# Overlapping the end of the projection phase with the start of the attention phase, with fewer set-up DMAs

A Trainium2 kernel in raw Bass, reviewed for correctness before it was run.

## The reference

~~~python
import numpy as np
import jax
import jax.numpy as jnp
def _softmax(x, axis=-1):
    return jax.nn.softmax(x, axis=axis)
def _gelu(x):
    return jax.nn.gelu(x, approximate=True)
def _silu(x):
    return jax.nn.silu(x)
def _sigmoid(x):
    return jax.nn.sigmoid(x)
def _layernorm(x, axis=-1, eps=1e-05):
    m = jnp.mean(x, axis=axis, keepdims=True)
    v = jnp.var(x, axis=axis, keepdims=True)
    return (x - m) / jnp.sqrt(v + eps)
def _scatter_add(tgt, idx, src, axis=0):
    return tgt.at[idx].add(src)
def _segment_sum(src, seg, n):
    return jax.ops.segment_sum(src, seg, n)
kernel_name = 'mk_seq_preln_d1_jaxref_r4_6c3fa7'
def setup_inputs(seed: int=0):
    np.random.seed(seed)
    _w = jnp.asarray
    def _L0_attn_setup():
        import jax, jax.numpy as jnp
        import numpy as np
        WIDTH = 256
        NUM_HEADS = 16
        HEAD_DIM = WIDTH // NUM_HEADS
        WINDOW = 64
        BATCH = 2
        SEQ = 512
        _MIN_LOGITS_VALUE = -1e+30
        key = jax.random.key(seed)
        ks = jax.random.split(key, 6)
        std = 1.0 / np.sqrt(WIDTH)
        x = jax.random.normal(ks[0], (BATCH, SEQ, WIDTH), dtype=jnp.float32)
        Wq = jax.random.normal(ks[1], (WIDTH, WIDTH), dtype=jnp.float32) * std
        Wk = jax.random.normal(ks[2], (HEAD_DIM, WIDTH), dtype=jnp.float32) * std
        Wv = jax.random.normal(ks[3], (HEAD_DIM, WIDTH), dtype=jnp.float32) * std
        Wf = jax.random.normal(ks[4], (WIDTH, WIDTH), dtype=jnp.float32) * std
        bf = jnp.zeros((WIDTH,), dtype=jnp.float32)
        return {'x': x, 'Wq': Wq, 'Wk': Wk, 'Wv': Wv, 'Wf': Wf, 'bf': bf}
    _L0_attn_in = _L0_attn_setup()
    def _L0_ffn_setup():
        import jax, jax.numpy as jnp
        import numpy as np
        ALPHA = 1.0
        key = jax.random.key(seed)
        ks = jax.random.split(key, 7)
        B, S, IN, OUT = (8, 2048, 256, 256)
        RANK, DDIM, UDIM = (4, 100, 50)
        return {'hidden_states': jax.random.normal(ks[0], (B, S, IN), dtype=jnp.float32), 'W': jax.random.normal(ks[1], (OUT, IN), dtype=jnp.float32) * 0.02, 'b': jax.random.normal(ks[2], (OUT,), dtype=jnp.float32) * 0.02, 'lora_down': jax.random.normal(ks[3], (RANK, DDIM), dtype=jnp.float32) * 0.1, 'lora_up': jax.random.normal(ks[4], (UDIM, RANK), dtype=jnp.float32) * 0.1, 'down_aux': jax.random.normal(ks[5], (DDIM, IN), dtype=jnp.float32) * 0.03, 'up_aux': jax.random.normal(ks[6], (OUT, UDIM), dtype=jnp.float32) * 0.03}
    _L0_ffn_in = _L0_ffn_setup()
    _d = {'L0_attn_x': _L0_attn_in['x'], 'L0_attn_Wq': _L0_attn_in['Wq'], 'L0_attn_Wk': _L0_attn_in['Wk'], 'L0_attn_Wv': _L0_attn_in['Wv'], 'L0_attn_Wf': _L0_attn_in['Wf'], 'L0_attn_bf': _L0_attn_in['bf'], 'L0_ffn_W': _L0_ffn_in['W'], 'L0_ffn_b': _L0_ffn_in['b'], 'L0_ffn_lora_down': _L0_ffn_in['lora_down'], 'L0_ffn_lora_up': _L0_ffn_in['lora_up'], 'L0_ffn_down_aux': _L0_ffn_in['down_aux'], 'L0_ffn_up_aux': _L0_ffn_in['up_aux']}
    _x0 = _d['L0_attn_x']
    _d['L0_attn_x'] = jax.random.normal(jax.random.fold_in(jax.random.key(seed), 1), (4, 2048, 256), dtype=_x0.dtype)
    del _x0
    return _d
def reference(L0_attn_x, L0_attn_Wq, L0_attn_Wk, L0_attn_Wv, L0_attn_Wf, L0_attn_bf, L0_ffn_W, L0_ffn_b, L0_ffn_lora_down, L0_ffn_lora_up, L0_ffn_down_aux, L0_ffn_up_aux):
    def _L0_attn_ref(x, Wq, Wk, Wv, Wf, bf):
        import jax, jax.numpy as jnp
        import numpy as np
        WIDTH = 256
        NUM_HEADS = 16
        HEAD_DIM = WIDTH // NUM_HEADS
        WINDOW = 64
        BATCH = 2
        SEQ = 512
        _MIN_LOGITS_VALUE = -1e+30
        b, t, _ = x.shape
        q = (x @ Wq.T).reshape(b, t, NUM_HEADS, HEAD_DIM)
        k = x @ Wk.T
        v = x @ Wv.T
        scale = 1.0 / np.sqrt(HEAD_DIM)
        logits = jnp.einsum('btnh,bsh->bnts', q, k) * scale
        pos = jnp.arange(t)
        mask = jnp.abs(pos[:, None] - pos[None, :]) <= WINDOW
        masked = jnp.where(mask[None, None, :, :], logits, _MIN_LOGITS_VALUE)
        probs = jax.nn.softmax(masked.astype(jnp.float32), axis=-1).astype(logits.dtype)
        out = jnp.einsum('bnts,bsh->btnh', probs, v).reshape(b, t, WIDTH)
        return out @ Wf.T + bf
    def _L0_ffn_ref(hidden_states, W, b, lora_down, lora_up, down_aux, up_aux):
        import jax, jax.numpy as jnp
        import numpy as np
        ALPHA = 1.0
        lilora_weight = up_aux @ (lora_up @ (lora_down @ down_aux))
        base = jnp.einsum('bsi,oi->bso', hidden_states, W) + b
        delta = jnp.einsum('bsi,oi->bso', hidden_states, lilora_weight)
        return base + ALPHA * delta
    x = L0_attn_x
    x = x + _L0_attn_ref(_layernorm(x, axis=-1), L0_attn_Wq, L0_attn_Wk, L0_attn_Wv, L0_attn_Wf, L0_attn_bf)
    x = x + _L0_ffn_ref(_layernorm(x, axis=-1), L0_ffn_W, L0_ffn_b, L0_ffn_lora_down, L0_ffn_lora_up, L0_ffn_down_aux, L0_ffn_up_aux)
    return x
_drawn_inputs = setup_inputs
def setup_inputs(seed=0):
    import zlib
    import numpy as np
    out = dict(_drawn_inputs(seed))
    spreads = {'L0_attn_bf': (0.0, 0.1)}
    factors = {'L0_ffn_b': 2.966,
     'L0_ffn_lora_down': 3.012,
     'L0_ffn_lora_up': 3.366,
     'L0_ffn_down_aux': 3.17,
     'L0_ffn_up_aux': 3.12}
    for name, (base, spread) in spreads.items():
        noise = np.random.default_rng([zlib.crc32(name.encode()), seed]).standard_normal(out[name].shape)
        drawn = base * np.exp(spread * noise) if base else spread * noise
        out[name] = jnp.asarray(drawn.astype(out[name].dtype))
    for name, factor in factors.items():
        out[name] = (out[name] * factor).astype(out[name].dtype)
    return out
~~~

## The kernel before

This version passed the check below.

~~~python
from contextlib import ExitStack
import concourse.bass as bass
from concourse import mybir
F32 = mybir.dt.float32
BF16 = mybir.dt.bfloat16
ALU = mybir.AluOpType
ACT = mybir.ActivationFunctionType
AX = mybir.AxisListType
P = 128
BATCH, SEQ, WIDTH = 4, 2048, 256
HEADS, HD = 16, 16
WINDOW = 64
TOKENS = BATCH * SEQ
TILE = 512
TILES = TOKENS // TILE
TJ = TILE // P
BLOCKS = TOKENS // P
BPS = SEQ // P
GQ = 32
GROUPS = P // GQ
GWIN = GQ + 2 * WINDOW
KWIN = P + 2 * WINDOW
LP = SEQ + 2 * WINDOW
VW = 32
KV = 2 * HD
PARTS = 3
KROWS = 6 * HD
KEDGE = KROWS + 1
KALL = KEDGE + PARTS
KSTORE = PARTS * HD + KALL - KROWS
FC = WIDTH // P
RING = 4
UNITS = 2 * GROUPS
STU = GROUPS + 1
NEG = -1.0e30
EPS = 1e-5
SCALE = HD ** -0.5
DDIM, UDIM, RANK = 100, 50, 4
S_DMAS = PARTS + TJ
K_DMAS = 3
Q_DMAS = 6
def wait(engine, semaphore, value):
    if isinstance(value, int) and value <= 0:
        return
    engine.wait_ge(semaphore, value)
def there(i, n):
    return not isinstance(i, int) or 0 <= i < n
def seen(count):
    return min(count, BLOCKS) if isinstance(count, int) else count
def build(nc, x, wq_t, wkv_t, wf_t, bf_rows, wffn_t, b_rows, down_t, up_t, down_aux, up_aux_t,
          edge_rows, onehot, corners, rem_mask, onehot_cols, ident, ident_b, out):
    q_scr = nc.dram_tensor("q_scratch", (PARTS, WIDTH, TOKENS), BF16, kind="Internal").ap()
    k_scr = nc.dram_tensor("k_scratch", (KSTORE, BATCH * LP), BF16, kind="Internal").ap()
    v_scr = nc.dram_tensor("v_scratch", (BATCH * LP, VW), F32, kind="Internal").ap()
    ctx = ExitStack()
    with ctx:
        def sb(name, shape, dt=F32):
            return ctx.enter_context(nc.sbuf_tensor(name, shape, dt))
        def sem(name):
            return ctx.enter_context(nc.semaphore(name))
        wq = sb("wq", [P, FC, WIDTH])
        wkv = sb("wkv", [P, FC, KV])
        wf = sb("wf", [P, FC, WIDTH])
        bf_bc = sb("bf_bc", [P, WIDTH])
        b_bc = sb("b_bc", [P, WIDTH])
        wffn = sb("wffn", [P, FC, WIDTH])
        weff = sb("weff", [P, FC, WIDTH])
        downT = sb("downT", [DDIM, RANK])
        upT = sb("upT", [RANK, UDIM])
        daux = sb("daux", [DDIM, WIDTH])
        uauxT = sb("uauxT", [UDIM, WIDTH])
        low1 = sb("low1", [RANK, WIDTH])
        low2 = sb("low2", [UDIM, WIDTH])
        hot = sb("hot", [GQ, P], BF16)
        corner = sb("corner", [GQ, 2, 2, GQ], BF16)
        remm = sb("remm", [GQ, P], BF16)
        hotc = sb("hotc", [GQ, HEADS * GQ], BF16)
        idf = sb("idf", [P, P])
        idb = sb("idb", [P, P], BF16)
        tick = sb("tick", [1, 1])
        ptick = sb("ptick", [1, GROUPS])
        neghalf = sb("neghalf", [P, TJ])
        bdmask = sb("bdmask", [P, GROUPS, VW])
        zero = sb("zero", [P, P])
        xt = sb("xt", [P, 2, TJ, WIDTH])
        st1 = sb("st1", [P, TJ, 6])
        mv1 = sb("mv1", [P, TJ, 2])
        ve1 = sb("ve1", [P, TJ])
        rs1 = sb("rs1", [P, TJ])
        xn = sb("xn", [P, 2, TJ, WIDTH])
        xnT = sb("xnT", [P, 2, FC, TILE])
        qp = sb("qp", [P, 2, PARTS, FC, TILE], BF16)
        qr = sb("qr", [P, FC, TILE])
        kvS = sb("kvS", [P, P])
        kp = sb("kp", [P, 2, PARTS, P], BF16)
        kr = sb("kr", [P, P])
        vn = sb("vn", [P, 2, TJ, VW])
        qin = sb("qin", [KROWS, 2, HEADS, 2 * P], BF16)
        qs = sb("qs", [KALL, RING, GROUPS, HEADS, GQ], BF16)
        ks = sb("ks", [KALL, RING, KWIN], BF16)
        vm = sb("vm", [P, RING, GROUPS + 1, VW])
        vbd = sb("vbd", [P, 2, GROUPS, VW])
        xr = sb("xr", [P, RING, WIDTH])
        mx = sb("mx", [P, 2, 16])
        mp = sb("mp", [P, P // 16, 16], BF16)
        mr = sb("mr", [P, 2, 16])
        mt = sb("mt", [PARTS * 16, 2, P], BF16)
        pm = sb("pm", [P, 2, GROUPS, HEADS * GQ])
        pr = sb("pr", [P, 2, HEADS * GQ])
        ot = sb("ot", [P, HEADS, VW])
        rden = sb("rden", [P, HEADS])
        on = sb("on", [P, WIDTH])
        onT = sb("onT", [P, FC, P])
        x2 = sb("x2", [P, WIDTH])
        st2 = sb("st2", [P, 6])
        mv2 = sb("mv2", [P, 2])
        ve2 = sb("ve2", [P, 1])
        rs2 = sb("rs2", [P, 1])
        x2n = sb("x2n", [P, WIDTH])
        x2nT = sb("x2nT", [P, FC, P])
        x2b = sb("x2b", [P, WIDTH])
        ob = sb("ob", [P, 4, WIDTH])
        bank = [ctx.enter_context(nc.psum_tensor(f"bank{i}", [P, 512], F32)) for i in range(5)]
        qbank = ctx.enter_context(nc.psum_tensor("qbank", [P, FC, 512], F32))
        b7 = ctx.enter_context(nc.psum_tensor("bank7", [P, 512], F32))
        sbank, tbank, pvbank, xtbank, trbank, dbank = bank[0:2], bank[2:4], bank[4], qbank[:, 0], qbank[:, 1], b7
        s_early = sem("s_early")
        s_const = sem("s_const")
        s_set = sem("s_set")
        s_zero = sem("s_zero")
        s_halo = sem("s_halo")
        s_low = sem("s_low")
        s_lowc = sem("s_lowc")
        s_weff = sem("s_weff")
        s_x1 = [sem(f"s_x1_{i}") for i in range(2)]
        s_st1, s_mv1, s_ve1, s_rs1, s_xn = (sem(n) for n in ("s_st1", "s_mv1", "s_ve1", "s_rs1", "s_xn"))
        s_tr1, s_xnT, s_q, s_kv, s_vt = (sem(n) for n in ("s_tr1", "s_xnT", "s_q", "s_kv", "s_vt"))
        s_q1, s_qr, s_q2, s_q3 = (sem(n) for n in ("s_q1", "s_qr", "s_q2", "s_q3"))
        s_kvs, s_k1, s_kr, s_k2, s_k3, s_vn = (sem(n) for n in ("s_kvs", "s_k1", "s_kr", "s_k2", "s_k3", "s_vn"))
        s_stq = [sem(f"s_stq{i}") for i in range(2)]
        s_stv = [sem(f"s_stv{i}") for i in range(2)]
        s_qin = [sem(f"s_qin{i}") for i in range(2)]
        s_qs = sem("s_qs")
        s_k = [sem(f"s_k_{i}") for i in range(RING)]
        s_v = [sem(f"s_v{i}") for i in range(RING)]
        s_xin = [sem(f"s_xin{i}") for i in range(RING // 2)]
        s_m = [sem(f"s_m{i}") for i in range(RING)]
        s_out = [sem(f"s_out{i}") for i in range(2)]
        s_sc, s_mx, s_mp1, s_mr1, s_mp2, s_mr2, s_mp = (sem(n) for n in (
            "s_sc", "s_mx", "s_mp1", "s_mr1", "s_mp2", "s_mr2", "s_mp"))
        s_mtp, s_mt = sem("s_mtp"), sem("s_mt")
        s_stp, s_ex, s_sel, s_vbd = (sem(n) for n in ("s_stp", "s_ex", "s_sel", "s_vbd"))
        s_pv, s_ot, s_rd, s_on = (sem(n) for n in ("s_pv", "s_ot", "s_rd", "s_on"))
        s_ntp, s_onT, s_wf, s_xb, s_x2, s_st2, s_mv2, s_ve2, s_rs2 = (sem(n) for n in (
            "s_ntp", "s_onT", "s_wf", "s_xb", "s_x2", "s_st2", "s_mv2", "s_ve2", "s_rs2"))
        s_x2n, s_xtp, s_x2nT, s_ffn, s_x2b, s_ob = (sem(n) for n in (
            "s_x2n", "s_xtp", "s_x2nT", "s_ffn", "s_x2b", "s_ob"))
        consts = [
            (idf[:], ident), (wkv[:], wkv_t.rearrange("(c p) n -> p c n", p=P)),
            (wq[:], wq_t.rearrange("(c p) n -> p c n", p=P)),
            (wf[:], wf_t.rearrange("(c p) n -> p c n", p=P)), (wffn[:], wffn_t.rearrange("(c p) n -> p c n", p=P)),
            (bf_bc[:], bf_rows), (b_bc[:], b_rows), (downT[:], down_t), (upT[:], up_t), (daux[:], down_aux),
            (uauxT[:], up_aux_t), (hot[:], onehot), (corner[:], corners), (remm[:], rem_mask),
            (hotc[:], onehot_cols), (idb[:], ident_b),
        ]
        EARLY = 3
        block = ctx.enter_context(nc.Block())
        def p1_loop(engine, step, end=TILES + 1):
            for s in range(-2, 4):
                step(s, s % 2)
            with engine.Fori(2, TILES // 2 - 2) as i:
                for u in range(2):
                    step(2 * i + u, u)
            for s in range(TILES - 4, end):
                step(s, s % 2)
        def p2_loop(engine, step):
            for n in range(-1, 8):
                step(n, n % 4)
            with engine.Fori(2, BLOCKS // 4 - 1) as t:
                for u in range(4):
                    step(4 * t + u, u)
            for n in range(BLOCKS - 4, BLOCKS + 5):
                step(n, n % 4)
        @block.sync
        def _(sp):
            def load_x(ld, par):
                sp.dma_start(xt[:, par], x[bass.ds(ld * TILE, TILE), :].rearrange("(j p) f -> p j f", p=P)
                             ).then_inc(s_x1[par], 16)
            load_x(0, 0)
            for dst, src in consts[:EARLY]:
                sp.dma_start(dst, src).then_inc(s_early, 16)
            load_x(1, 1)
            for dst, src in consts[EARLY:]:
                sp.dma_start(dst, src).then_inc(s_const, 16)
            sp.wait_ge(s_zero, 1)
            sp.dma_start(k_scr[PARTS * HD:KSTORE, :], edge_rows).then_inc(s_halo, 16)
            n_halo = 16
            for b in range(BATCH):
                for at in (b * LP, b * LP + WINDOW + SEQ):
                    sp.dma_start(k_scr[0:PARTS * HD, at:at + WINDOW], zero[0:PARTS * HD, 0:WINDOW // 2].bitcast(BF16)
                                 ).then_inc(s_halo, 16)
                    sp.dma_start(v_scr[at:at + WINDOW, :], zero[0:WINDOW, 0:VW]).then_inc(s_halo, 16)
                    n_halo += 32
            def p1(s, par):
                ld, pj, vt = s + 4, s, s - 1
                if there(ld, TILES):
                    wait(sp, s_xn, ld - 1)
                    load_x(ld, par)
                if there(pj, TILES):
                    wait(sp, s_q3, FC * (pj + 1))
                    for a in range(PARTS):
                        sp.dma_start(q_scr[a, :, bass.ds(pj * TILE, TILE)].rearrange("(c p) t -> p c t", p=P),
                                     qp[:, par, a]).then_inc(s_stq[par], 16)
                    wait(sp, s_k3, pj + 1)
                    at = pj * TILE + (pj // 4) * (LP - SEQ) + WINDOW
                    for j in range(TJ):
                        sp.dma_start(k_scr[0:PARTS * HD, bass.ds(at + j * P, P)].rearrange("(a d) t -> d a t", d=HD),
                                     kp[j * KV:j * KV + HD, par]).then_inc(s_stq[par], 16)
                if there(vt, TILES):
                    wait(sp, s_vn, vt + 1)
                    at = vt * TILE + (vt // 4) * (LP - SEQ) + WINDOW
                    sp.dma_start(v_scr[bass.ds(at, TILE), :].rearrange("(j p) c -> p j c", p=P),
                                 vn[:, 1 - par]).then_inc(s_stv[1 - par], 16)
            def p2(n, u):
                a, vb, xb_, m, e = n, n - 1, n - 2, n - 2, n - 5
                if u % 2 == 0 and there(a, BLOCKS):
                    wait(sp, s_qs, GROUPS * (a - 2))
                    row = 0
                    for part, copies in ((0, 3), (1, 2), (2, 1)):
                        for _ in range(copies):
                            sp.dma_start(qin[row:row + HD, u // 2],
                                         q_scr[part, :, bass.ds(a * P, 2 * P)].rearrange("(h d) t -> d h t", d=HD)
                                         ).then_inc(s_qin[u // 2], 16)
                            row += HD
                if there(a, BLOCKS):
                    wait(sp, s_stp, STU * (a - 3))
                    sl = u
                    at = a * P + (a // BPS) * (LP - SEQ)
                    for row, k_row, rows in ((0, 0, 3 * HD), (3 * HD, HD, 2 * HD), (5 * HD, 2 * HD, KSTORE - 2 * HD)):
                        sp.dma_start(ks[row:row + rows, sl], k_scr[k_row:k_row + rows, bass.ds(at, KWIN)]
                                     ).then_inc(s_k[sl], 16)
                if there(vb, BLOCKS):
                    sl = (u - 1) % 4
                    wait(sp, s_pv, vb - 3)
                    at = vb * P + (vb // BPS) * (LP - SEQ)
                    row = v_scr[bass.ds(at, P), :]
                    sp.dma_start(vm[:, sl], bass.AP(row.tensor, row.offset, [[VW, P], [GQ * VW, GROUPS + 1], [1, VW]])
                                 ).then_inc(s_v[sl], 16)
                if u % 2 == 0 and there(xb_, BLOCKS):
                    sl = (u - 2) % 4
                    wait(sp, s_x2, xb_ - 2)
                    sp.dma_start(xr[:, sl:sl + 2], x[bass.ds(xb_ * P, 2 * P), :].rearrange(
                        "(i p) f -> p i f", p=P)).then_inc(s_xin[sl // 2], 16)
                if there(m, BLOCKS):
                    sl = (u - 2) % 4
                    wait(sp, s_mt, m + 1)
                    sp.dma_start(qs[KEDGE:KALL, sl].rearrange("o g h q -> o (g h q)"), mt[:, u % 2]
                                 ).then_inc(s_m[sl], 16)
                if u % 2 == 0 and there(e, BLOCKS):
                    sl = (u - 6) % 4
                    wait(sp, s_ob, e + 1)
                    sp.dma_start(out[bass.ds((e - 1) * P, 2 * P), :].rearrange("(i p) f -> p i f", p=P),
                                 ob[:, sl:sl + 2]).then_inc(s_out[sl // 2], 16)
            p1_loop(sp, p1, TILES - 1)
            sp.wait_ge(s_halo, n_halo)
            sp.wait_ge(s_set, 2)
            sp.wait_ge(s_stq[0], S_DMAS * 16)
            sp.wait_ge(s_stv[0], 16)
            for n in range(2):
                p2(n, n % 4)
            for s in range(TILES - 1, TILES + 1):
                p1(s, s % 2)
            for par in range(2):
                sp.wait_ge(s_stq[par], S_DMAS * 16 * TILES // 2)
                sp.wait_ge(s_stv[par], 16 * TILES // 2)
            for n in range(2, 8):
                p2(n, n % 4)
            with sp.Fori(2, BLOCKS // 4) as t:
                for u in range(4):
                    p2(4 * t + u, u)
            for n in range(BLOCKS, BLOCKS + 5):
                p2(n, n % 4)
            for par in range(2):
                sp.wait_ge(s_out[par], 16 * BLOCKS // 4)
        @block.tensor
        def _(pe):
            pe.wait_ge(s_early, 16 * EARLY)
            def p1(s, par):
                tr, pj, vt = s + 1, s, s - 1
                def q(h):
                    if there(pj, TILES):
                        wait(pe, s_qr, FC * (pj - 1) + h + 1)
                        for c in range(FC):
                            mm = pe.matmul(qbank[:, h], wq[:, c, h * P:(h + 1) * P], xnT[:, par, c],
                                           start=(c == 0), stop=(c == FC - 1))
                        mm.then_inc(s_q, 1)
                if there(vt, TILES):
                    wait(pe, s_kvs, vt + 1)
                    wait(pe, s_vn, vt)
                    pe.transpose(bank[3][:, 0:P], kvS[:], idf[:]).then_inc(s_vt, 1)
                if there(pj, TILES):
                    wait(pe, s_xnT, (pj + 1) * FC)
                    wait(pe, s_kvs, pj)
                    for c in range(FC):
                        for j in range(TJ):
                            mm = pe.matmul(bank[2][j * KV:(j + 1) * KV, 0:P], wkv[:, c],
                                           xnT[:, par, c, j * P:(j + 1) * P], start=(c == 0), stop=(c == FC - 1),
                                           skip_group_check=True)
                    mm.then_inc(s_kv, 1)
                q(0)
                if there(tr, TILES):
                    wait(pe, s_xn, tr + 1)
                    wait(pe, s_xnT, tr * FC)
                    for c in range(FC):
                        for j in range(TJ):
                            mm = pe.transpose(bank[c][:, j * P:(j + 1) * P],
                                              xn[:, 1 - par, j, c * P:(c + 1) * P], idf[:])
                        mm.then_inc(s_tr1, 1)
                q(1)
            p1_loop(pe, p1)
            pe.wait_ge(s_const, 16 * (len(consts) - EARLY))
            pe.matmul(bank[4][0:RANK, 0:WIDTH], downT[:], daux[:], start=True, stop=True).then_inc(s_low, 1)
            pe.wait_ge(s_lowc, 1)
            pe.matmul(bank[4][0:UDIM, 0:WIDTH], upT[:], low1[:], start=True, stop=True).then_inc(s_low, 1)
            pe.wait_ge(s_lowc, 2)
            for c in range(FC):
                mm = pe.matmul(bank[4][:, c * WIDTH:(c + 1) * WIDTH], low2[:, c * P:(c + 1) * P], uauxT[:],
                               start=True, stop=True)
            mm.then_inc(s_low, 1)
            pe.wait_ge(s_xnT, FC * TILES)
            pe.wait_ge(s_qr, FC * TILES)
            pe.wait_ge(s_vn, TILES)
            pe.wait_ge(s_weff, 1)
            def scores(n, u, j):
                g, hp = j // 2, j % 2
                tile = sbank[j % 2]
                wait(pe, s_mx, UNITS * n + j - 1)
                for k in range(2):
                    h = 8 * hp + 4 * k
                    pe.matmul(tile[:, k * GWIN:(k + 1) * GWIN], qs[0:KEDGE, u, g, h:h + 4],
                              ks[0:KEDGE, u, g * GQ:g * GQ + GWIN], start=(k == 0), stop=False,
                              skip_group_check=True)
                dst = tile[:, 0:2 * GWIN].rearrange("p (k s c) -> p k s c", k=2, c=GQ)[:, :, 0:5:4, :]
                pe.matmul(dst, hot[:], corner[:], start=False, stop=True, skip_group_check=True).then_inc(s_sc, 1)
            def scores_t(n, u, j):
                tile = tbank[(STU * u + j) % 2]
                if j == 0:
                    wait(pe, s_m[u], 16 * (n // 4 + 1))
                wait(pe, s_ex, STU * n + j - 1)
                if j < GROUPS:
                    pe.matmul(tile[:, :], ks[0:KALL, u, j * GQ:j * GQ + P], qs[0:KALL, u, j],
                              start=True, stop=True).then_inc(s_stp, 1)
                else:
                    for g in range(GROUPS):
                        at = P + g * GQ
                        pe.matmul(tile[g * GQ:(g + 1) * GQ, :], ks[0:KALL, u, at:at + GQ],
                                  qs[0:KALL, u, g], start=True, stop=False,
                                  skip_group_check=True)
                    pe.matmul(tile[:, :], remm[:], hotc[:], start=False, stop=True,
                              skip_group_check=True).then_inc(s_stp, 1)
            def times_v(n, u, last):
                par = u % 2
                if last:
                    wait(pe, s_ex, STU * (n + 1))
                    wait(pe, s_vbd, n + 1)
                    pe.matmul(pvbank[:, :], vbd[:, par].rearrange("p g c -> p (g c)"), pr[:, par],
                              start=False, stop=True, skip_group_check=True).then_inc(s_pv, 1)
                else:
                    wait(pe, s_ot, n)
                    wait(pe, s_v[u], 16 * (n // 4 + 1))
                    wait(pe, s_sel, GROUPS * (n + 1))
                    for g in range(GROUPS):
                        pe.matmul(pvbank[g * VW:(g + 1) * VW, :], vm[:, u, g], pm[:, par, g],
                                  start=True, stop=False, skip_group_check=True)
            def p2(n, u):
                m, c, b, e = n - 1, n - 2, n - 3, n - 4
                um, uc, ub, ue = ((u - k) % 4 for k in (1, 2, 3, 4))
                def s(*units):
                    if there(n, BLOCKS):
                        for j in units:
                            scores(n, u, j)
                def st(j):
                    if there(c, BLOCKS):
                        scores_t(c, uc, j)
                if there(n, BLOCKS):
                    wait(pe, s_qs, GROUPS * (n + 1))
                    wait(pe, s_k[u], 16 * K_DMAS * (n // 4 + 1))
                s(0)
                if there(b, BLOCKS):
                    times_v(b, ub, 0)
                    times_v(b, ub, 1)
                s(1)
                if there(m, BLOCKS):
                    wait(pe, s_mp, m + 1)
                    wait(pe, s_onT, m - 2)
                    pe.transpose(trbank[:, 0:P // 2].bitcast(BF16), mp[:].rearrange("p a c -> p (a c)"),
                                 idb[:]).then_inc(s_mtp, 1)
                if there(e, BLOCKS):
                    wait(pe, s_x2n, e + 1)
                    wait(pe, s_x2nT, e)
                    for k in range(FC):
                        mm = pe.transpose(xtbank[:, k * P:(k + 1) * P], x2n[:, k * P:(k + 1) * P], idf[:])
                    mm.then_inc(s_xtp, 1)
                st(0)
                s(2)
                st(1)
                s(3)
                if there(e, BLOCKS):
                    wait(pe, s_x2nT, e + 1)
                    wait(pe, s_x2, e + 1)
                    for k in range(FC):
                        mm = pe.matmul(dbank[:, 0:WIDTH], x2nT[:, k], weff[:, k], start=(k == 0),
                                       stop=(k == FC - 1))
                    mm.then_inc(s_ffn, 1)
                st(2)
                if there(b, BLOCKS):
                    wait(pe, s_on, b + 1)
                    wait(pe, s_mt, seen(b + 3))
                    for k in range(FC):
                        mm = pe.transpose(trbank[:, k * P:(k + 1) * P], on[:, k * P:(k + 1) * P], idf[:])
                    mm.then_inc(s_ntp, 1)
                s(4)
                st(3)
                s(5, 6)
                if there(b, BLOCKS):
                    wait(pe, s_onT, b + 1)
                    wait(pe, s_ob, b)
                    for k in range(FC):
                        mm = pe.matmul(dbank[:, 0:WIDTH], onT[:, k], wf[:, k], start=(k == 0),
                                       stop=(k == FC - 1))
                    mm.then_inc(s_wf, 1)
                st(4)
                s(7)
            p2_loop(pe, p2)
        @block.scalar
        def _(act):
            def p1(s, par):
                tr, pj = s + 1, s
                def q1(h):
                    if there(pj, TILES):
                        wait(act, s_q, FC * pj + h + 1)
                        act.copy(qp[:, par, 0, h], qbank[:, h]).then_inc(s_q1, 1)
                if there(pj, TILES):
                    wait(act, s_kv, pj + 1)
                    wait(act, s_vt, pj)
                    wait(act, s_kr, pj)
                    act.copy(kvS[:], bank[2][:, 0:P]).then_inc(s_kvs, 1)
                    wait(act, s_stq[par], S_DMAS * 16 * (pj // 2))
                q1(0)
                if there(pj, TILES):
                    wait(act, s_kvs, pj + 1)
                    act.copy(kp[:, par, 2], kvS[:]).then_inc(s_k1, 1)
                if there(tr, TILES):
                    wait(act, s_q, FC * (tr - 1))
                    for c in range(FC):
                        wait(act, s_tr1, tr * FC + c + 1)
                        act.copy(xnT[:, 1 - par, c], bank[c][:, :]).then_inc(s_xnT, 1)
                if there(pj, TILES):
                    wait(act, s_kr, pj + 1)
                    act.copy(kp[:, par, 1], kr[:]).then_inc(s_k2, 1)
                q1(1)
                if there(pj, TILES):
                    for h in range(FC):
                        wait(act, s_qr, FC * pj + h + 1)
                        act.copy(qp[:, par, 1, h], qr[:, h]).then_inc(s_q2, 1)
            p1_loop(act, p1)
            act.wait_ge(s_low, 1)
            act.copy(low1[:], bank[4][0:RANK, 0:WIDTH]).then_inc(s_lowc, 1)
            act.wait_ge(s_low, 2)
            act.copy(low2[:], bank[4][0:UDIM, 0:WIDTH]).then_inc(s_lowc, 1)
            def exps(n, u, j):
                par = u % 2
                wait(act, s_stp, STU * n + j + 1)
                if j == 0:
                    wait(act, s_pv, n - 1)
                dst = pm[:, par, j] if j < GROUPS else pr[:, par]
                act.activation(dst, tbank[(STU * u + j) % 2][:, :], ACT.Exp, scale=SCALE).then_inc(s_ex, 1)
            def p2(n, u):
                m, c, b, e = n - 1, n - 2, n - 3, n - 4
                uc = (u - 2) % 4
                def ex(*units):
                    if there(c, BLOCKS):
                        for j in units:
                            exps(c, uc, j)
                def q_groups(*groups):
                    a, v = n + 1, (u + 1) % 4
                    if there(a, BLOCKS):
                        for g in groups:
                            wait(act, s_qin[v // 2], 16 * Q_DMAS * (a // 4 + 1))
                            wait(act, s_stp, STU * (a - 3))
                            at = (v % 2) * P + g * GQ
                            act.copy(qs[0:KROWS, v, g], qin[:, v // 2, :, at:at + GQ]).then_inc(s_qs, 1)
                q_groups(0, 1)
                if there(m, BLOCKS):
                    wait(act, s_mtp, m + 1)
                    wait(act, s_m[(u - 3) % 4], 16 * ((m - 2) // 4 + 1))
                    act.copy(mt[:, (u - 1) % 2], trbank[0:PARTS * 16, 0:P // 2].bitcast(BF16)).then_inc(s_mt, 1)
                if there(e, BLOCKS):
                    wait(act, s_xtp, e + 1)
                    wait(act, s_ffn, e)
                    act.copy(x2nT[:].rearrange("p c t -> p (c t)"), xtbank[:, 0:WIDTH]).then_inc(s_x2nT, 1)
                ex(0)
                q_groups(2)
                ex(1)
                q_groups(3)
                ex(2)
                if there(b, BLOCKS):
                    wait(act, s_ntp, b + 1)
                    wait(act, s_wf, b)
                    act.copy(onT[:].rearrange("p c t -> p (c t)"), trbank[:, 0:WIDTH]).then_inc(s_onT, 1)
                ex(3, 4)
            p2_loop(act, p2)
        @block.vector
        def _(dve):
            dve.memset(zero[:], 0.0).then_inc(s_zero, 1)
            dve.memset(neghalf[:], -0.5)
            dve.memset(bdmask[:], 0.0)
            dve.memset(vn[:], 0.0)
            dve.memset(mp[:], 0.0)
            dve.memset(qs[KROWS:KALL], 1.0).then_inc(s_set, 1)
            dve.wait_ge(s_set, 1)
            dve.memset(vn[:, :, :, HD:HD + 1], 1.0)
            for g in range(GROUPS):
                last = dve.memset(bdmask[g * GQ:(g + 1) * GQ, g], 1.0)
            last.then_inc(s_set, 1)
            def p1(s, par):
                ln, pj, vt = s + 2, s, s - 1
                if there(ln, TILES):
                    wait(dve, s_x1[par], 16 * (ln // 2 + 1))
                    wait(dve, s_mv1, TJ * ln)
                    for j in range(TJ):
                        dve.bn_stats(st1[:, j], xt[:, par, j]).then_inc(s_st1, 1)
                    wait(dve, s_st1, TJ * (ln + 1))
                    wait(dve, s_xn, ln)
                    dve.memset(tick[:], 0.0)
                    for j in range(TJ):
                        dve.bn_aggr(mv1[:, j], st1[:, j]).then_inc(s_mv1, 1)
                    wait(dve, s_mv1, TJ * (ln + 1))
                    wait(dve, s_rs1, ln)
                    dve.tensor_scalar(ve1[:], mv1[:, :, 1], EPS, None, ALU.add).then_inc(s_ve1, 1)
                def remainder(h):
                    if there(pj, TILES):
                        wait(dve, s_q1, FC * pj + h + 1)
                        wait(dve, s_q3, FC * (pj - 1) + h + 1)
                        dve.tensor_tensor(qr[:, h], qbank[:, h], qp[:, par, 0, h], ALU.subtract
                                          ).then_inc(s_qr, 1)
                remainder(0)
                if there(vt, TILES):
                    wait(dve, s_vt, vt + 1)
                    wait(dve, s_stv[1 - par], 16 * (vt // 2))
                    dve.tensor_copy(vn[:, 1 - par, :, 0:HD],
                                    bank[3][:, 0:P].rearrange("p (j c) -> p j c", c=KV)[:, :, HD:KV]
                                    ).then_inc(s_vn, 1)
                if there(ln, TILES):
                    wait(dve, s_rs1, ln + 1)
                    wait(dve, s_tr1, FC * (ln - 1))
                    for j in range(TJ):
                        last = dve.tensor_scalar(xn[:, par, j], xt[:, par, j], mv1[:, j, 0:1], rs1[:, j:j + 1],
                                                 ALU.subtract, ALU.mult)
                    last.then_inc(s_xn, 1)
                remainder(1)
            p1_loop(dve, p1)
            dve.wait_ge(s_const, 16 * (len(consts) - EARLY))
            dve.wait_ge(s_low, 3)
            dve.tensor_tensor(weff[:].rearrange("p c n -> p (c n)"), bank[4][:, :],
                              wffn[:].rearrange("p c n -> p (c n)"), ALU.add).then_inc(s_weff, 1)
            def p2(n, u):
                m, b, e = n - 1, n - 3, n - 4
                par = u % 2
                def mx_(*units):
                    if there(n, BLOCKS):
                        for j in units:
                            wait(dve, s_sc, UNITS * n + j + 1)
                            dve.tensor_reduce(mx[:, par, 2 * j:2 * j + 2],
                                              sbank[j % 2][:, 0:2 * GWIN].rearrange("p (k c) -> p k c", k=2),
                                              AX.X, ALU.max).then_inc(s_mx, 1)
                m_ = mx[:, (u - 1) % 2]
                if there(e, BLOCKS):
                    wait(dve, s_st2, e + 1)
                    dve.memset(tick[:], 0.0)
                    dve.bn_aggr(mv2[:], st2[:]).then_inc(s_mv2, 1)
                if there(m, BLOCKS):
                    wait(dve, s_mx, UNITS * (m + 1))
                    wait(dve, s_mtp, m)
                    dve.tensor_copy(mp[:, 0], m_).then_inc(s_mp1, 1)
                if there(e, BLOCKS):
                    wait(dve, s_mv2, e + 1)
                    dve.tensor_scalar(ve2[:], mv2[:, 1:2], EPS, None, ALU.add).then_inc(s_ve2, 1)
                if there(m, BLOCKS):
                    wait(dve, s_mp1, m + 1)
                    dve.tensor_tensor(mr[:, 0], m_, mp[:, 0], ALU.subtract).then_inc(s_mr1, 1)
                    wait(dve, s_mr1, m + 1)
                    dve.tensor_copy(mp[:, 1], mr[:, 0]).then_inc(s_mp2, 1)
                mx_(0)
                if there(m, BLOCKS):
                    wait(dve, s_mp2, m + 1)
                    dve.tensor_tensor(mp[:, 2], mr[:, 0], mp[:, 1], ALU.subtract).then_inc(s_mp, 1)
                if there(e, BLOCKS):
                    wait(dve, s_rs2, e + 1)
                    wait(dve, s_xtp, e)
                    dve.tensor_scalar(x2n[:], x2[:], mv2[:, 0:1], rs2[:], ALU.subtract, ALU.mult
                                      ).then_inc(s_x2n, 1)
                if there(b, BLOCKS):
                    wait(dve, s_pv, b + 1)
                    wait(dve, s_on, b)
                    dve.transpose(ot[:].rearrange("p h c -> p (h c)"), pvbank[:, :]).then_inc(s_ot, 1)
                mx_(1)
                if there(b, BLOCKS):
                    wait(dve, s_ot, b + 1)
                    dve.reciprocal(rden[:], ot[:, :, HD]).then_inc(s_rd, 1)
                mx_(2)
                if there(b, BLOCKS):
                    wait(dve, s_rd, b + 1)
                    wait(dve, s_ntp, b)
                    dve.tensor_tensor(on[:].rearrange("p (h d) -> p h d", d=HD), ot[:, :, 0:HD],
                                      rden[:].unsqueeze(2).to_broadcast([P, HEADS, HD]), ALU.mult
                                      ).then_inc(s_on, 1)
                mx_(3)
                if there(e, BLOCKS):
                    wait(dve, s_ffn, e + 1)
                    wait(dve, s_x2b, e + 1)
                    wait(dve, s_out[u % 4 // 2], 16 * (e // 4))
                    dve.tensor_tensor(ob[:, u], dbank[:, 0:WIDTH], x2b[:], ALU.add).then_inc(s_ob, 1)
                mx_(4, 5, 6)
                if there(b, BLOCKS):
                    wait(dve, s_wf, b + 1)
                    wait(dve, s_xb, b + 1)
                    wait(dve, s_x2b, b)
                    dve.tensor_tensor(x2[:], dbank[:, 0:WIDTH], xr[:, (u - 3) % 4], ALU.add).then_inc(s_x2, 1)
                if there(b, BLOCKS):
                    wait(dve, s_x2, b + 1)
                    dve.bn_stats(st2[:], x2[:]).then_inc(s_st2, 1)
                mx_(7)
            p2_loop(dve, p2)
        @block.gpsimd
        def _(pool):
            pool.wait_ge(s_set, 2)
            def p1(s, par):
                ln, pj = s + 2, s
                if there(ln, TILES):
                    wait(pool, s_ve1, ln + 1)
                    wait(pool, s_xn, ln)
                    pool.tensor_tensor(rs1[:], ve1[:], neghalf[:], ALU.pow).then_inc(s_rs1, 1)
                if there(pj, TILES):
                    wait(pool, s_k1, pj + 1)
                    wait(pool, s_k3, pj)
                    pool.tensor_tensor(kr[:], kvS[:], kp[:, par, 2], ALU.subtract).then_inc(s_kr, 1)
                    wait(pool, s_k2, pj + 1)
                    pool.tensor_tensor(kp[:, par, 0], kr[:], kp[:, par, 1], ALU.subtract).then_inc(s_k3, 1)
                    for h in range(FC):
                        wait(pool, s_q2, FC * pj + h + 1)
                        pool.tensor_tensor(qp[:, par, 2, h], qr[:, h], qp[:, par, 1, h], ALU.subtract
                                           ).then_inc(s_q3, 1)
            p1_loop(pool, p1)
            pool.wait_ge(s_const, 16 * (len(consts) - EARLY))
            def p2(n, u):
                c, e = n - 2, n - 4
                uc = (u - 2) % 4
                def select(g):
                    wait(pool, s_ex, STU * c + g + 1)
                    pool.tensor_tensor(ptick[:, g:g + 1], neghalf[0:1, 0:1], neghalf[0:1, 0:1], ALU.add)
                    v = pm[0:GQ, uc % 2, g].rearrange("p (h q) -> p h q", h=HEADS)
                    pool.affine_select(out=v, in_=v, compare_op=ALU.is_ge, fill=0.0, base=0,
                                       pattern=[[0, HEADS], [-1, GQ]], channel_multiplier=1).then_inc(s_sel, 1)
                if there(e, BLOCKS):
                    wait(pool, s_ve2, e + 1)
                    wait(pool, s_x2n, e)
                    pool.tensor_tensor(rs2[:], ve2[:], neghalf[:, 0:1], ALU.pow).then_inc(s_rs2, 1)
                    wait(pool, s_x2, e + 1)
                    wait(pool, s_ob, e)
                    pool.tensor_tensor(x2b[:], x2[:], b_bc[:], ALU.add).then_inc(s_x2b, 1)
                if there(c, BLOCKS):
                    wait(pool, s_v[uc], 16 * (c // 4 + 1))
                    wait(pool, s_pv, c - 1)
                    pool.tensor_tensor(vbd[:, uc % 2], vm[:, uc, GROUPS].unsqueeze(1).to_broadcast([P, GROUPS, VW]),
                                       bdmask[:], ALU.mult).then_inc(s_vbd, 1)
                    wait(pool, s_xin[uc // 2], 16 * (c // 4 + 1))
                    pool.tensor_tensor(xr[:, uc], xr[:, uc], bf_bc[:], ALU.add).then_inc(s_xb, 1)
                    for g in range(GROUPS):
                        select(g)
            p2_loop(pool, p2)
def kernel(L0_attn_x, L0_attn_Wq, L0_attn_Wk, L0_attn_Wv, L0_attn_Wf, L0_attn_bf, L0_ffn_W, L0_ffn_b,
           L0_ffn_lora_down, L0_ffn_lora_up, L0_ffn_down_aux, L0_ffn_up_aux):
    import ml_dtypes
    import numpy as np
    import concourse.bacc as bacc
    from concourse.bass_utils import run_bass_kernel_spmd
    bf = ml_dtypes.bfloat16
    f = np.float32
    wkv = np.concatenate([np.asarray(L0_attn_Wk), np.asarray(L0_attn_Wv)], axis=0).T
    edge = np.zeros((1 + PARTS, BATCH, LP), f)
    edge[0, :, 0:WINDOW] = NEG
    edge[0, :, WINDOW + SEQ:] = NEG
    edge[1:] = -1.0
    i = np.arange(GQ)
    onehot = np.tile(np.eye(GQ, dtype=f), (1, P // GQ))
    corner = np.zeros((GQ, 2, 2, GQ), f)
    corner[:, :, 0] = np.where(i[None, :] < i[:, None], NEG, 0.0)[:, None, :]
    corner[:, :, 1] = np.where(i[None, :] > i[:, None], NEG, 0.0)[:, None, :]
    rem = np.tile(np.where(i[None, :] > i[:, None], NEG, 0.0), (1, GROUPS))
    data = {
        "x": np.asarray(L0_attn_x).reshape(TOKENS, WIDTH),
        "wq_t": np.asarray(L0_attn_Wq).T, "wkv_t": wkv, "wf_t": np.asarray(L0_attn_Wf).T,
        "bf_rows": np.broadcast_to(np.asarray(L0_attn_bf), (P, WIDTH)),
        "wffn_t": np.asarray(L0_ffn_W).T, "b_rows": np.broadcast_to(np.asarray(L0_ffn_b), (P, WIDTH)),
        "down_t": np.asarray(L0_ffn_lora_down).T, "up_t": np.asarray(L0_ffn_lora_up).T,
        "down_aux": np.asarray(L0_ffn_down_aux), "up_aux_t": np.asarray(L0_ffn_up_aux).T,
        "edge_rows": edge.reshape(1 + PARTS, BATCH * LP).astype(bf),
        "onehot": onehot.astype(bf), "corners": corner.astype(bf), "rem_mask": rem.astype(bf),
        "onehot_cols": np.tile(np.eye(GQ, dtype=f), (1, HEADS)).astype(bf),
        "ident": np.eye(P, dtype=f), "ident_b": np.eye(P, dtype=f).astype(bf),
    }
    nc = bacc.Bacc("TRN2", target_bir_lowering=False, num_devices=1)
    arrays, args = {}, []
    for name, a in data.items():
        arrays[f"in_{name}"] = a = np.ascontiguousarray(a)
        args.append(nc.dram_tensor(f"in_{name}", a.shape, mybir.dt.from_np(a.dtype), kind="ExternalInput").ap())
    args.append(nc.dram_tensor("out_y", (TOKENS, WIDTH), F32, kind="ExternalOutput").ap())
    build(nc, *args)
    r = run_bass_kernel_spmd(nc, [arrays], core_ids=[0])
    return r.results[0]["out_y"].reshape(BATCH, SEQ, WIDTH)
~~~

## The change

The change removes the bubble between the two phases by weaving the last two projection steps, the three-stage build of the effective FFN weight and attention steps -1, 0 and 1 together through a shared `between` sequence on the four compute engines. The constant-one row of `qs` now arrives by DMA from `ones_row` instead of a vector memset over four rows. The zero halos of `k_scr` and `v_scr` are written with four strided DMAs instead of sixteen. In the steady loop the FFN matmul and the output add move ahead of score unit 3 so that the output path finishes earlier.

~~~diff
--- before.py
+++ after.py
@@ -47,9 +47,10 @@
     return not isinstance(i, int) or 0 <= i < n
 def seen(count):
     return min(count, BLOCKS) if isinstance(count, int) else count
 def build(nc, x, wq_t, wkv_t, wf_t, bf_rows, wffn_t, b_rows, down_t, up_t, down_aux, up_aux_t,
-          edge_rows, onehot, corners, rem_mask, onehot_cols, ident, ident_b, out):
+          edge_rows, onehot, corners, rem_mask, onehot_cols, ident, ident_b,
+          ones_row, out):
     q_scr = nc.dram_tensor("q_scratch", (PARTS, WIDTH, TOKENS), BF16, kind="Internal").ap()
     k_scr = nc.dram_tensor("k_scratch", (KSTORE, BATCH * LP), BF16, kind="Internal").ap()
     v_scr = nc.dram_tensor("v_scratch", (BATCH * LP, VW), F32, kind="Internal").ap()
     ctx = ExitStack()
@@ -161,21 +162,31 @@
             (wf[:], wf_t.rearrange("(c p) n -> p c n", p=P)), (wffn[:], wffn_t.rearrange("(c p) n -> p c n", p=P)),
             (bf_bc[:], bf_rows), (b_bc[:], b_rows), (downT[:], down_t), (upT[:], up_t), (daux[:], down_aux),
             (uauxT[:], up_aux_t), (hot[:], onehot), (corner[:], corners), (remm[:], rem_mask),
             (hotc[:], onehot_cols), (idb[:], ident_b),
+            (qs[KROWS:KEDGE].rearrange("o r g h q -> o (r g h q)"), ones_row),
         ]
         EARLY = 3
         block = ctx.enter_context(nc.Block())
-        def p1_loop(engine, step, end=TILES + 1):
+        def p1_loop(engine, step):
             for s in range(-2, 4):
                 step(s, s % 2)
             with engine.Fori(2, TILES // 2 - 2) as i:
                 for u in range(2):
                     step(2 * i + u, u)
-            for s in range(TILES - 4, end):
+            for s in range(TILES - 4, TILES - 1):
                 step(s, s % 2)
+        def between(p1, setup, p2):
+            p2(-1, 3)
+            setup(0)
+            p1(TILES - 1, 1)
+            p2(0, 0)
+            setup(1)
+            p1(TILES, 0)
+            p2(1, 1)
+            setup(2)
         def p2_loop(engine, step):
-            for n in range(-1, 8):
+            for n in range(2, 8):
                 step(n, n % 4)
             with engine.Fori(2, BLOCKS // 4 - 1) as t:
                 for u in range(4):
                     step(4 * t + u, u)
@@ -193,15 +204,14 @@
             for dst, src in consts[EARLY:]:
                 sp.dma_start(dst, src).then_inc(s_const, 16)
             sp.wait_ge(s_zero, 1)
             sp.dma_start(k_scr[PARTS * HD:KSTORE, :], edge_rows).then_inc(s_halo, 16)
-            n_halo = 16
-            for b in range(BATCH):
-                for at in (b * LP, b * LP + WINDOW + SEQ):
-                    sp.dma_start(k_scr[0:PARTS * HD, at:at + WINDOW], zero[0:PARTS * HD, 0:WINDOW // 2].bitcast(BF16)
-                                 ).then_inc(s_halo, 16)
-                    sp.dma_start(v_scr[at:at + WINDOW, :], zero[0:WINDOW, 0:VW]).then_inc(s_halo, 16)
-                    n_halo += 32
+            for at in (0, WINDOW + SEQ):
+                sp.dma_start(k_scr[0:PARTS * HD, :].rearrange("r (b l) -> r b l", b=BATCH)[:, :, at:at + WINDOW],
+                             zero[0:PARTS * HD, :].bitcast(BF16)).then_inc(s_halo, 16)
+                sp.dma_start(v_scr.rearrange("(b l) c -> l b c", b=BATCH)[at:at + WINDOW],
+                             zero[0:WINDOW, :]).then_inc(s_halo, 16)
+            HALO = 16 * 5
             def p1(s, par):
                 ld, pj, vt = s + 4, s, s - 1
                 if there(ld, TILES):
                     wait(sp, s_xn, ld - 1)
@@ -260,11 +270,10 @@
                     sl = (u - 6) % 4
                     wait(sp, s_ob, e + 1)
                     sp.dma_start(out[bass.ds((e - 1) * P, 2 * P), :].rearrange("(i p) f -> p i f", p=P),
                                  ob[:, sl:sl + 2]).then_inc(s_out[sl // 2], 16)
-            p1_loop(sp, p1, TILES - 1)
-            sp.wait_ge(s_halo, n_halo)
-            sp.wait_ge(s_set, 2)
+            p1_loop(sp, p1)
+            sp.wait_ge(s_halo, HALO)
             sp.wait_ge(s_stq[0], S_DMAS * 16)
             sp.wait_ge(s_stv[0], 16)
             for n in range(2):
                 p2(n, n % 4)
@@ -317,21 +326,26 @@
                                               xn[:, 1 - par, j, c * P:(c + 1) * P], idf[:])
                         mm.then_inc(s_tr1, 1)
                 q(1)
             p1_loop(pe, p1)
-            pe.wait_ge(s_const, 16 * (len(consts) - EARLY))
-            pe.matmul(bank[4][0:RANK, 0:WIDTH], downT[:], daux[:], start=True, stop=True).then_inc(s_low, 1)
-            pe.wait_ge(s_lowc, 1)
-            pe.matmul(bank[4][0:UDIM, 0:WIDTH], upT[:], low1[:], start=True, stop=True).then_inc(s_low, 1)
-            pe.wait_ge(s_lowc, 2)
-            for c in range(FC):
-                mm = pe.matmul(bank[4][:, c * WIDTH:(c + 1) * WIDTH], low2[:, c * P:(c + 1) * P], uauxT[:],
-                               start=True, stop=True)
-            mm.then_inc(s_low, 1)
-            pe.wait_ge(s_xnT, FC * TILES)
-            pe.wait_ge(s_qr, FC * TILES)
-            pe.wait_ge(s_vn, TILES)
-            pe.wait_ge(s_weff, 1)
+            def setup(k):
+                if k == 0:
+                    pe.wait_ge(s_const, 16 * (len(consts) - EARLY))
+                    pe.matmul(bank[4][0:RANK, 0:WIDTH], downT[:], daux[:], start=True, stop=True
+                              ).then_inc(s_low, 1)
+                    pe.wait_ge(s_xnT, FC * TILES)
+                elif k == 1:
+                    pe.wait_ge(s_lowc, 1)
+                    pe.matmul(bank[4][0:UDIM, 0:WIDTH], upT[:], low1[:], start=True, stop=True).then_inc(s_low, 1)
+                    pe.wait_ge(s_qr, FC * TILES)
+                else:
+                    pe.wait_ge(s_lowc, 2)
+                    for c in range(FC):
+                        mm = pe.matmul(bank[4][:, c * WIDTH:(c + 1) * WIDTH], low2[:, c * P:(c + 1) * P], uauxT[:],
+                                       start=True, stop=True)
+                    mm.then_inc(s_low, 1)
+                    pe.wait_ge(s_vn, TILES)
+                    pe.wait_ge(s_weff, 1)
             def scores(n, u, j):
                 g, hp = j // 2, j % 2
                 tile = sbank[j % 2]
                 wait(pe, s_mx, UNITS * n + j - 1)
@@ -403,16 +417,16 @@
                     mm.then_inc(s_xtp, 1)
                 st(0)
                 s(2)
                 st(1)
-                s(3)
                 if there(e, BLOCKS):
                     wait(pe, s_x2nT, e + 1)
                     wait(pe, s_x2, e + 1)
                     for k in range(FC):
                         mm = pe.matmul(dbank[:, 0:WIDTH], x2nT[:, k], weff[:, k], start=(k == 0),
                                        stop=(k == FC - 1))
                     mm.then_inc(s_ffn, 1)
+                s(3)
                 st(2)
                 if there(b, BLOCKS):
                     wait(pe, s_on, b + 1)
                     wait(pe, s_mt, seen(b + 3))
@@ -430,8 +444,9 @@
                                        stop=(k == FC - 1))
                     mm.then_inc(s_wf, 1)
                 st(4)
                 s(7)
+            between(p1, setup, p2)
             p2_loop(pe, p2)
         @block.scalar
         def _(act):
             def p1(s, par):
@@ -463,12 +478,15 @@
                     for h in range(FC):
                         wait(act, s_qr, FC * pj + h + 1)
                         act.copy(qp[:, par, 1, h], qr[:, h]).then_inc(s_q2, 1)
             p1_loop(act, p1)
-            act.wait_ge(s_low, 1)
-            act.copy(low1[:], bank[4][0:RANK, 0:WIDTH]).then_inc(s_lowc, 1)
-            act.wait_ge(s_low, 2)
-            act.copy(low2[:], bank[4][0:UDIM, 0:WIDTH]).then_inc(s_lowc, 1)
+            def setup(k):
+                if k == 0:
+                    act.wait_ge(s_low, 1)
+                    act.copy(low1[:], bank[4][0:RANK, 0:WIDTH]).then_inc(s_lowc, 1)
+                elif k == 1:
+                    act.wait_ge(s_low, 2)
+                    act.copy(low2[:], bank[4][0:UDIM, 0:WIDTH]).then_inc(s_lowc, 1)
             def exps(n, u, j):
                 par = u % 2
                 wait(act, s_stp, STU * n + j + 1)
                 if j == 0:
@@ -508,17 +526,17 @@
                     wait(act, s_ntp, b + 1)
                     wait(act, s_wf, b)
                     act.copy(onT[:].rearrange("p c t -> p (c t)"), trbank[:, 0:WIDTH]).then_inc(s_onT, 1)
                 ex(3, 4)
+            between(p1, setup, p2)
             p2_loop(act, p2)
         @block.vector
         def _(dve):
             dve.memset(zero[:], 0.0).then_inc(s_zero, 1)
             dve.memset(neghalf[:], -0.5)
             dve.memset(bdmask[:], 0.0)
             dve.memset(vn[:], 0.0)
-            dve.memset(mp[:], 0.0)
-            dve.memset(qs[KROWS:KALL], 1.0).then_inc(s_set, 1)
+            dve.memset(mp[:], 0.0).then_inc(s_set, 1)
             dve.wait_ge(s_set, 1)
             dve.memset(vn[:, :, :, HD:HD + 1], 1.0)
             for g in range(GROUPS):
                 last = dve.memset(bdmask[g * GQ:(g + 1) * GQ, g], 1.0)
@@ -559,12 +577,15 @@
                                                  ALU.subtract, ALU.mult)
                     last.then_inc(s_xn, 1)
                 remainder(1)
             p1_loop(dve, p1)
-            dve.wait_ge(s_const, 16 * (len(consts) - EARLY))
-            dve.wait_ge(s_low, 3)
-            dve.tensor_tensor(weff[:].rearrange("p c n -> p (c n)"), bank[4][:, :],
-                              wffn[:].rearrange("p c n -> p (c n)"), ALU.add).then_inc(s_weff, 1)
+            def setup(k):
+                if k == 0:
+                    dve.wait_ge(s_const, 16 * (len(consts) - EARLY))
+                elif k == 2:
+                    dve.wait_ge(s_low, 3)
+                    dve.tensor_tensor(weff[:].rearrange("p c n -> p (c n)"), bank[4][:, :],
+                                      wffn[:].rearrange("p c n -> p (c n)"), ALU.add).then_inc(s_weff, 1)
             def p2(n, u):
                 m, b, e = n - 1, n - 3, n - 4
                 par = u % 2
                 def mx_(*units):
@@ -614,15 +635,14 @@
                     wait(dve, s_ntp, b)
                     dve.tensor_tensor(on[:].rearrange("p (h d) -> p h d", d=HD), ot[:, :, 0:HD],
                                       rden[:].unsqueeze(2).to_broadcast([P, HEADS, HD]), ALU.mult
                                       ).then_inc(s_on, 1)
-                mx_(3)
                 if there(e, BLOCKS):
                     wait(dve, s_ffn, e + 1)
                     wait(dve, s_x2b, e + 1)
                     wait(dve, s_out[u % 4 // 2], 16 * (e // 4))
                     dve.tensor_tensor(ob[:, u], dbank[:, 0:WIDTH], x2b[:], ALU.add).then_inc(s_ob, 1)
-                mx_(4, 5, 6)
+                mx_(3, 4, 5, 6)
                 if there(b, BLOCKS):
                     wait(dve, s_wf, b + 1)
                     wait(dve, s_xb, b + 1)
                     wait(dve, s_x2b, b)
@@ -630,8 +650,9 @@
                 if there(b, BLOCKS):
                     wait(dve, s_x2, b + 1)
                     dve.bn_stats(st2[:], x2[:]).then_inc(s_st2, 1)
                 mx_(7)
+            between(p1, setup, p2)
             p2_loop(dve, p2)
         @block.gpsimd
         def _(pool):
             pool.wait_ge(s_set, 2)
@@ -651,9 +672,11 @@
                         wait(pool, s_q2, FC * pj + h + 1)
                         pool.tensor_tensor(qp[:, par, 2, h], qr[:, h], qp[:, par, 1, h], ALU.subtract
                                            ).then_inc(s_q3, 1)
             p1_loop(pool, p1)
-            pool.wait_ge(s_const, 16 * (len(consts) - EARLY))
+            def setup(k):
+                if k == 0:
+                    pool.wait_ge(s_const, 16 * (len(consts) - EARLY))
             def p2(n, u):
                 c, e = n - 2, n - 4
                 uc = (u - 2) % 4
                 def select(g):
@@ -677,8 +700,9 @@
                     wait(pool, s_xin[uc // 2], 16 * (c // 4 + 1))
                     pool.tensor_tensor(xr[:, uc], xr[:, uc], bf_bc[:], ALU.add).then_inc(s_xb, 1)
                     for g in range(GROUPS):
                         select(g)
+            between(p1, setup, p2)
             p2_loop(pool, p2)
 def kernel(L0_attn_x, L0_attn_Wq, L0_attn_Wk, L0_attn_Wv, L0_attn_Wf, L0_attn_bf, L0_ffn_W, L0_ffn_b,
            L0_ffn_lora_down, L0_ffn_lora_up, L0_ffn_down_aux, L0_ffn_up_aux):
     import ml_dtypes
@@ -708,8 +732,9 @@
         "edge_rows": edge.reshape(1 + PARTS, BATCH * LP).astype(bf),
         "onehot": onehot.astype(bf), "corners": corner.astype(bf), "rem_mask": rem.astype(bf),
         "onehot_cols": np.tile(np.eye(GQ, dtype=f), (1, HEADS)).astype(bf),
         "ident": np.eye(P, dtype=f), "ident_b": np.eye(P, dtype=f).astype(bf),
+        "ones_row": np.ones((1, RING * HEADS * P), bf),
     }
     nc = bacc.Bacc("TRN2", target_bir_lowering=False, num_devices=1)
     arrays, args = {}, []
     for name, a in data.items():
~~~

## The check

The check is the build for the chip, then a run in the instruction-level simulator with its race detector on. The run must end, and the outputs must be finite and agree with the reference within bounds. The ways it can end:

A. it passes
B. a data race: two accesses to the same memory (SBUF, PSUM or DRAM) that nothing orders, a PSUM bank conflict among them
C. a semaphore race: a wait that different increments can meet, or an increment or clear that is not ordered with a wait and can change what the wait sees
D. deadlock or hang: instructions wait on each other for ever, whether the build finds the cycle, the simulator stops, or the run times out
E. NaN or inf turns up in an output or on the way
F. wrong values: finite, but they differ from the reference by more than the check allows
G. a read of memory that was never written or still holds another tile's data, or an access out of bounds
H. the build refuses the kernel: no space, an operand or instruction that the hardware rules do not allow, or a check of the builder such as low-precision accumulation
I. the chip stops the program with an error

## The review, before the run

**Trip coverage.** `p1_loop` runs -2..3, 4..11 (`Fori(2, 6)`) and 12..14. `between` adds 15 with parity 1 and 16 with parity 0. Attention runs -1, 0, 1 in `between`, then 2..7, 8..59 and 60..68. Nothing is lost or repeated, and every slot argument equals `n % 4`. SP keeps its old order: p1 to 14, p2(0), p2(1), p1(15), p1(16), the full store waits, then p2(2).

**PSUM reuse, the main risk.** The Trainium skill's page on PSUM says two engines on one bank and quadrant raise an error.
- Scores in p2(0) write banks 0 and 1. PE `setup(0)` waits `s_xnT` at 32, which ACT reaches in p1(14) (`tr = 15`). Steps 15 and 16 have no `tr`, so they never touch these banks.
- In p2(1), the `mp` transpose writes `qbank[:, 1]`. `setup(1)` waits `s_qr` at 32. DVE's last remainder comes after `s_q1`, so both ACT and DVE have finished reading.
- Banks 2 and 3 are first written as `tbank` in p2(2). PE has waited `s_kvs` at 16 in p1(16) and `s_vn` at 16 in `setup(2)`.
- Bank 4 holds the low-rank chain. `s_lowc` at 1 and 2 guards each overwrite, and `s_weff` comes before `times_v`, first used in p2(3).

**Deadlock across the weave.**
- ACT p2(-1) waits `s_qin[0]` at 96. SP p2(0) issues those six loads after p1(14), which needs only steps up to 14 elsewhere.
- ACT `setup(0)` waits `s_low` at 1, which PE issues before p1(15). PE `setup(1)` waits `s_lowc` at 1. ACT `setup(1)` waits `s_low` at 2. PE `setup(2)` waits `s_lowc` at 2. DVE `setup(2)` waits `s_low` at 3. The chain has no cycle.
- ACT p2(1) waits `s_qin[1]`, which SP issues in p2(2) after all stores. Those need p1(15) and p1(16), which every compute engine runs before p2(1). SP issues the load before its own `s_mt` wait.
- PE p2(1) needs `s_qs` at 8 (ACT p2(0)) and `s_mp` at 1 (DVE p2(1), after score unit 0). Neither needs ACT p2(1).
- DVE p1(16) waits `s_stv[1]` at 112. Tiles 1, 3, …, 13 give seven stores, the last issued in SP p1(14).

**Moved `s(3)` and `mx_(3)`.** DVE now waits `s_ffn` after `mx_(2)`. PE reaches that FFN matmul after `s(2)` and `st(1)`, which need `mx_(0)` and earlier exps. `x2nT` depends on `x2n`, issued earlier on DVE. No path needs `mx_(3)`. `dbank` is still guarded by `wait(pe, s_x2, e + 1)` and `wait(pe, s_ob, b)`.

**`qs` rows.** The DMA writes partition 96 only; 4·4·16·32 = 8192 elements match `ones_row`. PE waits all 14 late constants before reading. Rows 97..99 are no longer preset, but `scores` reads only `0:KEDGE`, and `scores_t` waits `s_m` for the slot's DMA. ACT writes rows 0..95, so dropping SP's `s_set` wait exposes no overlap. `mp` still gets its memset, now carrying `s_set`.

**Halos.** The K target is [48, 4, 64] against [48, 256] bf16; the V target is [64, 4, 32] against [64, 128] fp32. Counts match, and offsets 0 and 2112 hit both ends of each 2176-long batch. They are disjoint from token stores. Five DMAs give `HALO` = 80. Unequal shapes with equal counts already passed in the `mt` to `qs` copy ([48, 128] into [3, 2048]).

**Other checks.** The argument order of `build` matches `data`. Pool and DVE wait `s_const` in `setup(0)` before using constants; ACT reads none of them. Arithmetic is unchanged.

The halo DMAs, with a 3-D target against a 2-D source, deserve the least trust, then the weave order; both close on the lines above.

Chances: A 89%, B 3%, C 1%, D 3%, E 0.5%, F 1%, G 0.5%, H 2%, I 0%.

Forecast: A

## The result

The version passed the check.

## Which parts matter

Each of these was run through the same check:

- the change without its part at lines 321 to 434 (from `pe.wait_ge(s_const, 16 * (len(consts) - EARLY))`) of the kernel before: deadlocked ("DeadlockException: Deadlock detected! / simulate(): machine quiescent with 13 timeline(s) still parked — deadlock: /   core 0 I-2579: parked on SemWait { wait: SyncWait { sync_type: semaphore, id: 118, ant_name: Some("s_kv"), wait_mode: sem_ge_imm, wait_value: Some(16), wait_reg: None }, receive_overhead_ns: 4 }")
- the change without its part at lines 467 to 520 (from `act.wait_ge(s_low, 1)`) of the kernel before: failed with a data race ("RaceCondition: Single-core race (core 0) / WRITE(qs) without proper synchronization with prior op WRITE(qs) which is DVE instruction #6, but this WRITE is only synchronized with DVE instructions through #0. The current op is SDMA packets on HWDGE queue of SP (qSPDynamicHW) engines 0 (#18 on engine 0). / Prior Instruction I-3253 : DVE Memset out=[dt.bfloat16@qs_set+786432:[[8192, 4], [1, 8192]]] mode=Const constant=16256  update:S[s_set]++1")

## Why

**The shared trip lists.** `p1_loop` now stops after step 14 and `p2_loop` starts at 2. The trips in between, p1(15), p1(16) and p2(-1), p2(0), p2(1), exist on a compute engine only through `between(p1, setup, p2)`. SP writes out its own trips.

The run without the PE part shows what this means. There PE has p1 up to 14, then the old straight-line low-rank code, then p2 from 2. Its `s_kv` stops at 15.

ACT runs p2(-1), then `setup(0)`, then p1(15), where `wait(act, s_kv, pj + 1)` asks for 16. The report shows that wait on `s_kv`, value 16. No PE line left in that variant can raise it, so a lost trip is enough for the hang. By reading, PE then stands at `pe.wait_ge(s_lowc, 2)`, which ACT raises only in `setup(1)`, after p1(15). The report prints only one of its 13 parked timelines.

**The weave order.** In the full change the low-rank chain alternates.
- PE `setup(0)` raises `s_low` to 1, and ACT `setup(0)` copies and raises `s_lowc` to 1.
- PE `setup(1)` raises `s_low` to 2, and ACT `setup(1)` raises `s_lowc` to 2.
- PE `setup(2)` raises `s_low` to 3, and DVE adds and raises `s_weff`.

Between these stages, PE p2(0) needs `s_qs` at 4 from ACT p2(-1) and `s_mx` from DVE p2(0). Neither comes after ACT's wait for `s_low` at 2, which needs PE `setup(1)`. ACT p2(1) waits `s_qin[1]`, which SP issues only after the last stores. The steps feeding those stores come before p2(1) on every compute engine.

**The constant row.** The second run restores the old ACT code and also `dve.memset(qs[KROWS:KALL], 1.0)`, which is line 520. The detector names that memset, DVE instruction #6, against an SP DMA write to `qs` ordered with DVE only through #0. That fits the `ones_row` load, which SP issues before `sp.wait_ge(s_zero, 1)`. Both writes put 1.0 in row 96, and the race is still reported.

In the passing version the memset is gone. Row 96 has one writer, and PE waits all 14 late constants before reading it. Rows 97 to 99 are written by the `mt` DMA and awaited through `s_m`. `s_set` moved to the `mp` memset, so the count of 2 still holds.

**PSUM reuse.** Banks 0 and 1 pass to the scores after `pe.wait_ge(s_xnT, FC * TILES)`. Banks 2 and 3 pass on after `s_kvs` at 16 and `pe.wait_ge(s_vn, TILES)`. `qbank[:, 1]` is covered by `pe.wait_ge(s_qr, FC * TILES)`. It is also covered by `wait(pe, s_mp, m + 1)`, because DVE writes `mp` in p2(1), after its last remainder. Some of these waits overlap, so dropping one need not break anything (not run).

**The moved FFN.** DVE now waits `s_ffn` before `mx_(3)`. PE's FFN stands before `s(3)`, which needs only two reduced units. Had the FFN been placed after `s(5, 6)`, score unit 5 would wait for four reduced units, the fourth being `mx_(3)`, while DVE held at `s_ffn` before it. That would deadlock (not run).

**Halos.** One edge DMA and four halo DMAs give `HALO = 16 * 5`, and SP waits the full total.

**Not settled.** Both left-out parts were large. The first bundles the weave with the FFN move. The second also drops ACT's trips, and the race stopped it before that could show. No run isolates a single setup wait, the halo shapes or the FFN move.

## On a chip

The pass does not show that the overlap saves time on a chip, nor that the PSUM hand-overs hold at real engine timing. The Trainium skill's page on PSUM says that two engines meeting in one bank and quadrant give error 1004 and mostly wrong data. That the hand-overs hold rests on the semaphore waits in the code; for the speed nothing is shown.

## The review in hindsight

The forecast was right. The steps that decided it were the trip count, "`between` adds 15 with parity 1 and 16 with parity 0", and the engine-by-engine walk through the weave. The first left-out run hung on the sixteenth `s_kv`, the kind of count that walk closed.

One gap is real. On `qs` the review wrote "The DMA writes partition 96 only" and "ACT writes rows 0..95, so dropping SP's `s_set` wait exposes no overlap". It noted that rows 97..99 are no longer preset. It did not say that deleting the DVE memset is what leaves row 96 with one writer. The memset covered `KROWS:KALL`, and the `ones_row` DMA is issued ahead of any SP wait on DVE. The second run turned on that point.

The review also gave `s_qr` as the guard of `qbank[:, 1]`. `s_mp` orders that place too.

## What to carry to other kernels

When a loop helper shared by several engines is shortened, count on each engine where the removed trips went; one engine left on the old form can starve the others, as the wait on `s_kv` at 16 showed. When an initialising write moves from one engine to a DMA, remove the old write or order the two, since the race detector reports two unordered writers even when both store the same constant. When set-up work is woven between two phases, list each engine's order and check that no wait needs a line that stands after a wait on its own result.
